# A change to a kernel

A Trainium2 kernel in raw Bass. Each change is traced through the code before it is run; then its result is given, and at the end why.

## The inputs

From the reference program:

~~~python
kernel_name = 'mk_gnn_preln_d4_gnn_r32_7e534f'
~~~

The reference program's inputs, by name, type and shape:

~~~text
x: float32 [3125, 128]
src: int32 [50000]
dst: int32 [50000]
edge_attr_32: float32 [50000, 32]
edge_attr_64: float32 [50000, 64]
edge_type_5: int32 [50000]
node_type_3: int32 [3125]
L0_gnn_We: float32 [3, 64, 128]
L0_gnn_be: float32 [3, 128]
L0_gnn_W1: float32 [3, 128, 128]
L0_gnn_b1: float32 [3, 128]
L0_gnn_W2: float32 [3, 128, 128]
L0_gnn_b2: float32 [3, 128]
L0_gnn_gamma: float32 [3, 128]
L0_gnn_beta: float32 [3, 128]
L1_gnn_WQ: float32 [5, 128, 128]
L1_gnn_WK: float32 [5, 128, 128]
L1_gnn_WV: float32 [5, 128, 128]
L1_gnn_a_vec: float32 [256]
L2_gnn_W_Q: float32 [3, 8, 16, 16]
L2_gnn_W_K: float32 [3, 8, 16, 16]
L2_gnn_W_V: float32 [3, 8, 16, 16]
L2_gnn_W_edge: float32 [5, 8, 16, 16]
L2_gnn_mu: float32 [8, 5]
L2_gnn_W_out: float32 [128, 128]
L2_gnn_b_out: float32 [128]
L2_gnn_ln1_g: float32 [128]
L2_gnn_ln1_b: float32 [128]
L2_gnn_W1: float32 [128, 512]
L2_gnn_b1: float32 [512]
L2_gnn_W2: float32 [512, 128]
L2_gnn_b2: float32 [128]
L2_gnn_ln2_g: float32 [128]
L2_gnn_ln2_b: float32 [128]
L3_gnn_W1: float32 [128, 288]
L3_gnn_b1: float32 [128]
L3_gnn_W2: float32 [128, 128]
L3_gnn_b2: float32 [128]
L3_gnn_Wu: float32 [128, 128]
L3_gnn_bu: float32 [128]
L3_gnn_gamma: float32 [128]
L3_gnn_beta: float32 [128]
~~~

## The kernel

This version passes the check below. Parts that the changes do not touch are left out, as marked.

~~~python
from contextlib import ExitStack
import numpy as np
import concourse.bass as bass
from concourse import mybir
F32 = mybir.dt.float32
I32 = mybir.dt.int32
BF16 = mybir.dt.bfloat16
U8 = mybir.dt.uint8
ALU = mybir.AluOpType
ACT = mybir.ActivationFunctionType
DVE, PE = mybir.EngineType.DVE, mybir.EngineType.PE
AX = mybir.AxisListType.X
P = 128
N, E, D = 3125, 50000, 128
NBLK = (N + P - 1) // P
NPAD = NBLK * P
# ... lines 17 to 21 left out
EP, EC = 125, 400
# ... lines 23 to 26 left out
SC = 8
FILL = 13
SPARE = 2 * SC * P
HEAD = 16
# ... lines 31 to 40 left out
LN_EPS = 1e-5
GRP = (NBLK + 3) // 4
NA = 18
# ... lines 44 to 46 left out
def build(nc, a, out):
    ctx = ExitStack()
    with ctx:
# ... lines 50 to 57 left out
        tab0 = dram("table_gine", [NPAD, D])
# ... lines 59 to 74 left out
        X = sb("X", [P, NBLK, D])
        HA = sb("HA", [P, NBLK * (D + W2N)])
        H, AG = HA[:, 0:NPAD].rearrange("p (b d) -> p b d", b=NBLK), HA[:, NPAD:NBLK * (D + W2N)]
# ... lines 78 to 101 left out
        stat = sb("stat", [P, 4, 32])
        lnst = sb("lnst", [P, NBLK, 6])
        pcol = sb("pcol", [P, 2])
        wt = sb("wt", [P, 1300])
        bc = sb("bc", [P, 4, D])
# ... lines 107 to 110 left out
        T = [aren[:, i * NPAD:(i + 1) * NPAD] for i in range(5)]
        slotr = sb("slotr", [P, 2, SC], I32)
# ... lines 113 to 115 left out
        ln_var, ln_std = sem("variance_ready"), sem("deviation_ready")
        w_in = sem("weights_in")
        t_out = sem("table_out")
# ... lines 119 to 122 left out
        rows_ch = sem("records_chain")
        rank_sem, trs_sem = sem("places_chain"), sem("tr_score_chain")
        bn_done = sem("feature_statistics")
        outs_set, cent, rstd_set = sem("layer_out_set"), sem("node_rows_set"), sem("inverse_deviation_set")
        resets_in = [sem(f"reset_rows_in{h}") for h in range(4)]
        dve_made, pe_made, act_made = sem("dve_made"), sem("pe_made"), sem("act_made")
        (x_padded, h_ready, slot_fields, ends_set, ends_taken, relv_set, kq_set, sc_set, seg_in, seg_set, gm_set, comb_in, mr_set, mw_cleared, kron_cleared, node_parts) = range(1, 17)
        (rows_turned, ends_turned, relv_ps, kq_ps, sc_turned, seg_back, rel_sums, tr_sums) = range(1, 9)
        (dst_rows, src_rows, key_rows, ends_copied, seg_exp, comb_exp) = range(1, 7)
        rowsd_out = sem("slot_rows_out")
        rel_in = [sem(f"rel_values_in{h}") for h in range(4)]
        rel_out = [sem(f"rel_values_out{h}") for h in range(4)]
        drin = [sem(f"dst_rows_in{h}") for h in range(4)]
        srin = [sem(f"lookup_rows_in{h}") for h in range(4)]
        values_in = [sem(f"slot_values_in{h}") for h in range(4)]
# ... lines 138 to 144 stand in the diff
            def __init__(self, eng):
                self.eng, self.n = eng, 0
            def to(self, stage):
                upto = STAGES.index(stage) + 1
                assert upto > self.n, stage
                while self.n < upto:
                    self.n += 1
                    self.eng.drain()
                    self.eng.sem_inc(joined, 1)
                    self.eng.wait_ge(joined, 5 * self.n)
        class Chain:
            def __init__(self, eng, s):
                self.eng, self.s, self.n, self.base = eng, s, 0, 0
            def __call__(self, ins):
                self.n += 1
                ins.then_inc(self.s, 1)
                self.eng.wait_ge(self.s, self.base + self.n)
            def loop(self, start, stop, body, step=1):
# ... lines 163 to 166 left out
                with self.eng.Fori(start + step, stop, step) as i:
# ... lines 168 to 198 left out
        def run(eng, stages, of=0, head=0):
            deep = max(lag for lag, _ in stages)
# ... lines 201 to 208 left out
            with eng.Fori(lead, NB // 4) as r:
# ... lines 210 to 213 left out
        def halves(eng, body, n):
# ... lines 215 to 217 left out
            with eng.Fori(2, n // 2) as i:
# ... lines 219 to 222 left out
        def blocks_of(eng, which, t):
            _, values = nc.values_load_multi_w_load_instructions(
# ... lines 225 to 227 left out
        class Sems:
            def __init__(self, p, *names, gath=False, ea=False):
                self.of = {n: sem(f"{p}_{n}") for n in names}
# ... lines 231 to 234 left out
        qg = Sems("gine", "edge", "onehot", "added", "relu", "sums", "acc", gath=True, ea=True)
# ... lines 236 to 241 left out
        qp = Sems("mp", "onehot", "onehotT", "node", "added", "relu", "sums", "acc", gath=True, ea=True)
# ... lines 243 to 253 left out
        cum = aren[0:EP, 0:NBLK * EC].rearrange("p (b c) -> p b c", b=NBLK)
        def spare(n, rows=EP):
            return aren[0:rows, NBLK * EC + n * EC:NBLK * EC + (n + 1) * EC]
        dsti, srci, eti, bki, slot = (spare(n).bitcast(I32) for n in (0, 1, 2, 3, 10))
        bkf, dstf, zero, slotf = (spare(n) for n in (4, 5, 7, 8))
        masks = H[0:EP, :, :].rearrange("p b d -> p (b d)").bitcast(U8)[:, 0:NBLK * EC].rearrange("p (b c) -> p b c", b=NBLK)
        fields = AG[0:EP, 0:4 * EC].rearrange("p (c f) -> p c f", f=4)
        iota_t, nbf = score[:, 0:NT], score[:, NT:2 * NT]
        recb = T[2][:, 0:2 * SC * REC].rearrange("p (h c r) -> p h c r", h=2, c=SC)
# ... lines 263 to 268 left out
        cnt, prefix, tot, nt_f = (stat[:, q, 0:NBLK] for q in range(4))
# ... lines 270 to 312 left out
        Xf = X[:, :, :].rearrange("p b d -> p (b d)")
# ... lines 314 to 325 left out
        Hf = HA[:, 0:NPAD]
        W_out, W_1, W_2 = wt[:, 0:D], wt[:, D:D + FF], wt[:, D + FF:D + 2 * FF]
        bout_row, ln2b_row = wt[:, D + 2 * FF:2 * D + 2 * FF], tri[:, :]
        MW = T[4][:, 1600:1600 + 5 * D]
        mp_rows = T[4][:, 1600 + 5 * D:1600 + 8 * D].rearrange("p (q d) -> p q d", q=3)
        W_c = MW[:, 3 * D:4 * D]
        W2m, b2c, b2wide = flat_msg[:, 0:D], flat_msg[0:NBLK, D:2 * D], small2[:, 3, 0:NBLK]
        KR = score[0:33, 0:NPAD]
        DG = gm[:, :, :, :].rearrange("p a b c -> p (a b c)")[0:33, 0:P]
        hidden = [v[:, 0:2048].rearrange("p (c n) -> p c n", c=4) for v in (oh[:, :, :, :].rearrange("p a b d -> p (a b d)"), flat_ring)]
        in_w = {}
        def layer(l):
            return 3 * D * (l % 2), 2 * (l % 2), 2 * (l % 2)
        sum_at = 0
# ... lines 340 to 346 stand in the diff
        kept_at = scaled_dve[2] + NBLK - NA
        elu_at = kept_at + GRP
        hr_at = elu_at + GRP
        hs_dve, hs_act = hr_at + NBLK, FREE0 + 2 * GRP
        def group_blocks(z):
            return range(4 * z, min(NBLK, 4 * z + 4))
        def group_units(z):
            return range(2 * z, min(-(-NBLK // 2), 2 * z + 2))
        def unit_blocks(u):
            return range(2 * u, min(NBLK, 2 * u + 2))
        def table_counts():
            full, free, made = {}, {}, {}
            f, a, d = FULL0, hs_act + NA, hs_dve + NBLK - NA
            for i in range(GRP + 2):
# ... lines 361 to 377 left out
        def tail_counts():
            full, free, made = {}, {}, {}
            f, a, d = FULL1, FREE1, DVE1
            for i in range(GRP + 1):
                if i < GRP:
                    f, a, d = f + 1, a + 1, d + 1
                    full["mean", i], free["mean", i], made["mean", i] = f, a, d
# ... lines 385 to 390 left out
            a, d = a + NA, d + GRP + 2 * NBLK - NA
# ... lines 392 to 405 left out
            a, d = a + NBLK, d + 3 * NBLK + GRP - NA
            free["s3"], made["node"] = a, d
            a, d = a + NA, d + GRP
# ... lines 409 to 431 left out
        def scaled_upto(eng, n, which):
            eng.wait_ge(pn_free, tfree[which] + min(n, NA))
            if n > NA:
                eng.wait_ge(cent, tmade[which] + n - NA)
        def h_scaled(eng, n):
            eng.wait_ge(pn_free, hs_act + min(n, NA))
            if n > NA:
                eng.wait_ge(cent, hs_dve + n - NA)
# ... lines 440 to 445 left out
        def blocks_scaled(eng, n, l):
            eng.wait_ge(pn_free, scaled_act[l] + min(n, NA))
            if n > NA:
                eng.wait_ge(cent, scaled_dve[l] + n - NA)
        def per_block(v):
            return v.unsqueeze(2).to_broadcast([P, NBLK, D])
        def per_feature(v):
            return v.unsqueeze(1).to_broadcast([P, NBLK, D])
        block = ctx.enter_context(nc.Block())
        @block.sync
        def _(sp):
            join = Join(sp)
            w = [0]
            def load(dst, src, **how):
                w[0] += 16
                sp.dma_start(dst, src, **how).then_inc(w_in, 16)
            def landed():
                sp.wait_ge(w_in, w[0])
            def rowbc(q, src):
                load(bc[:, q, :], src.rearrange("(a d) -> a d", a=1).to_broadcast([P, D]))
            def column(j, src):
                load(col[:, j:j + 1], src.rearrange("(d a) -> d a", a=1))
            def table(tab, src, n):
                sp.dma_start(tab.rearrange("(b p) d -> p b d", p=P), src).then_inc(t_out, 16)
                sp.wait_ge(t_out, 16 * n)
            sp.dma_start(dsti, a["dst"].rearrange("(p c) -> p c", p=EP)).then_inc(el_in, 16)
            sp.dma_start(srci, a["src"].rearrange("(p c) -> p c", p=EP)).then_inc(el_in, 16)
            sp.dma_start(eti, a["edge_type_5"].rearrange("(p c) -> p c", p=EP)).then_inc(el_in, 16)
            sp.wait_ge(dve_made, x_padded)
            load(X[:, 0:NBLK - 1, :], a["x"][0:(NBLK - 1) * P, :].rearrange("(b p) d -> p b d", p=P))
            load(X[0:LASTROWS, NBLK - 1, :], a["x"][(NBLK - 1) * P:N, :])
            def layer_weights(l):
                o, c, r = layer(l)
                load(wt[0:EA, o:o + D], a["L0_gnn_We"][l])
                load(wt[EA:EA + 1, o:o + D], a["L0_gnn_be"][l].rearrange("(a d) -> a d", a=1))
                load(wt[:, o + D:o + 2 * D], a["L0_gnn_W1"][l])
                load(wt[:, o + 2 * D:o + 3 * D], a["L0_gnn_W2"][l])
                column(c, a["L0_gnn_b1"][l])
                column(c + 1, a["L0_gnn_b2"][l])
                if l < 2:
                    column(4 + l, a["L0_gnn_beta"][l])
                rowbc(r, a["L0_gnn_gamma"][l])
                rowbc(r + 1, a["L0_gnn_beta"][l])
                in_w[l] = w[0]
            landed()
            sp.wait_ge(cst2, 3)
            rv = rec[0:NT * P, :].rearrange("(g p s) r -> g p s r", p=P, s=FILL)
            for g in range(NT // FILL):
                sp.dma_start(rv[g], fillb).then_inc(fill_out, 16)
            sp.wait_ge(fill_out, 16 * (NT // FILL))
            sp.wait_ge(el_in, 48)
            join.to("slots")
            e64 = a["edge_attr_64"].rearrange("(p c) d -> p c d", p=EP)
            e32 = a["edge_attr_32"].rearrange("(p c) d -> p c d", p=EP)
            def rows_in(i, h, k):
                if late(k, 2):
                    sp.wait_ge(scat[h], i * (16 * SC))
                sp.dma_start(recb[0:EP, h, :, 0:EA], e64[:, bass.ds(k * SC, SC), :]).then_inc(att_in[h], 16)
                sp.dma_start(recb[0:EP, h, :, EA:EA + EB], e32[:, bass.ds(k * SC, SC), :]).then_inc(att_in[h], 16)
# ... lines 505 to 520 stand in the diff
                    for n, (b0, b1) in enumerate(CHUNKS):
                        blocks_scaled(sp, b1, l - 1)
                        sp.dma_start(tab0.rearrange("(b p) d -> p b d", p=P)[:, b0:b1, :], T3[0][:, b0:b1, :]).then_inc(t_out, 16)
                if l == 1:
                    layer_weights(2)
                def slots_in(t):
                    if t.late(4):
                        sp.wait_ge(qs["moved"], t.n - 3)
                    sp.dma_start(recin[:, t.s4], rt[:, bass.ds(t.k * B, B), :]).then_inc(rin[t.s4], 16)
                def attrs(t):
                    if t.late(2):
                        sp.wait_ge(qg["edge"], t.n - 1)
                    if l == 0:
                        sp.wait_ge(rout[t.h], t.i * 16 + 16)
                    sp.dma_start(ear[0:EA, t.h, :], eat[bass.ds(t.k, 1), 0:EA, :].rearrange("a p c -> p (a c)")).then_inc(qg.ea[t.h], 16)
# ... lines 536 to 552 left out
            join.to("rel_vectors")
# ... lines 554 to 581 left out
            for z in range(GRP + 1):
                if z < GRP:
                    for b in group_blocks(z):
                        sp.wait_ge(pn_free, free["qv", b // 2])
                        sp.dma_start(t2b[b][:, :, 1, :], T3[4][:, b, :].unsqueeze(1).to_broadcast([P, NREL, D])).then_inc(t_out, 16)
# ... lines 587 to 593 left out
            sp.wait_ge(t_out, 16 * (7 + NBLK))
            join.to("tr_values")
# ... lines 596 to 627 left out
            join.to("tr_zero")
# ... lines 629 to 638 left out
            for z in range(GRP):
                sp.wait_ge(pn_free, tfree["tab", z])
                sp.dma_start(by_group(z, t3v), by_group(z, T3[0])).then_inc(t_out, 16)
# ... lines 642 to 647 left out
            for z0, z1 in ((0, 3), (3, 5), (5, 6)):
                sp.wait_ge(cent, tmade["out"] + z1)
                sp.dma_start(ov[:, 4 * z0:4 * z1, :], X[:, 4 * z0:4 * z1, :]).then_inc(fin, 16)
            sp.wait_ge(cent, tmade["out"] + GRP)
            sp.dma_start(out[(NBLK - 1) * P:N, :], X[0:LASTROWS, NBLK - 1, :]).then_inc(fin, 16)
            sp.wait_ge(fin, 64)
        @block.gpsimd
        def _(pool):
            join = Join(pool)
# ... lines 657 to 659 left out
            pool.memset(T[2][:, 0:2 * SC * REC], 0.0).then_inc(cst, 1)
            pool.iota(slotr[:, :, :], pattern=[[SC * P, 2], [P, SC]], base=NT * P, channel_multiplier=1).then_inc(cst, 1)
# ... lines 662 to 671 left out
            join.to("slots")
            def scatter(i, h, k):
                pool.wait_ge(rec_rdy, k + 1)
                pool.sem_inc(pool_go, 1)
                for c in range(SC):
                    pool.indirect_dma_start(
                        out=rec[:, :], out_offset=bass.IndirectOffsetOnAxis(ap=slotr[:, h, c:c + 1], axis=0),
                        in_=recb[:, h, c, :], in_offset=None).then_inc(scat[h], 16)
            halves(pool, scatter, EC // SC)
            def gathers(q, free, table, width, idx, of=0, first=False):
                for k in range(NB):
                    n = k + of * NB
                    if first:
                        pool.wait_ge(qs["fields"], 4 * k + 4)
                    if n >= 4:
                        pool.wait_ge(q[free], n - 3)
                    for j in range(B):
                        pool.indirect_dma_start(
# ... lines 690 to 697 stand in the diff
            pool.wait_ge(rows_out[0], 16 * 13)
            pool.wait_ge(rows_out[1], 16 * 12)
            for k in range(NB):
                if k >= 4:
                    pool.wait_ge(qa.gath[k % 4], 16 * B * (k // 4))
                if k >= DEEP:
                    pool.wait_ge(rel_out[k % 4], 16 * ((k - DEEP) // 4 + 1))
                for j in range(B):
                    pool.indirect_dma_start(
                        out=vdeep[:, k % DEEP, j, :], out_offset=None, in_=tab1[:, :],
                        in_offset=bass.IndirectOffsetOnAxis(ap=idx5[:, k * B + j:k * B + j + 1], axis=0)).then_inc(qa.gath[k % 4], 16)
            join.to("tr_values")
            for k in range(NB):
                if k >= 4:
                    pool.wait_ge(qm["scores"], k - 3)
                    pool.wait_ge(values_out[k % 4], 16 * (k // 4))
                for j in range(B):
                    pool.indirect_dma_start(
                        out=kvring[:, k % 4, j, :], out_offset=None, in_=tab2[:, :],
                        in_offset=bass.IndirectOffsetOnAxis(ap=idx5[:, k * B + j:k * B + j + 1], axis=0)).then_inc(qm.gath[k % 4], 16)
            join.to("tr_zero")
            pool.wait_ge(t_out, 16 * (7 + NBLK + GRP))
            gathers(qp, "added", tab3, D, idx1)
        @block.vector
        def _(dve):
            join = Join(dve)
            ch = Chain(dve, dve_ch)
            V = nc.vector
# ... lines 726 to 762 stand in the diff
            ch(V.tensor_copy(iota_t, idx5[:, 0:NT]))
            ch(V.tensor_copy(iota_n[:, :], idx5[:, 0:P]))
            ch(V.tensor_copy(iota_b[:, :], idx5[:, 0:P]))
            ch(V.memset(X[:, NBLK - 1, :], 0.0))
            ch(V.memset(ear[EA:EA + 1, :, :], 1.0))
            dve.sem_inc(dve_made, 1)
            ch(V.memset(zero, 0.0))
            ch(V.memset(slotf, 0.0))
            ch(V.memset(nbf, 0.0))
            ch(V.memset(idx1[:, :], 0))
            ch(V.memset(idx5[:, :], 0))
            dve.wait_ge(el_in, 48)
            ch(V.tensor_single_scalar(bki, dsti, 7, ALU.arith_shift_right))
            ch(V.tensor_copy(bkf, bki))
            ch(V.tensor_copy(dstf, dsti))
# ... lines 778 to 790 left out
            ch(V.tensor_copy(cnt[0:EP], cum[:, :, EC - 1]))
            dve.sem_inc(cnt_rdy, 1)
# ... lines 793 to 800 left out
            ch(tt(wst, wend, nt_f, ALU.subtract))
# ... lines 802 to 804 left out
            dve.sem_inc(cnt_rdy, 1)
# ... lines 806 to 809 left out
            join.to("slots")
            def build_rows(i, h, k):
                dve.wait_ge(att_in[h], i * 32 + 32)
                if late(k, 2):
                    dve.wait_ge(scat[h], i * (16 * SC))
                V.tensor_scalar(slotr[0:EP, h, :], slot[:, bass.ds(k * SC, SC)], 0.0, None, ALU.add).then_inc(rows_ch, 1)
                V.tensor_scalar(recb[0:EP, h, :, EA + EB:REC], fields[:, bass.ds(k * SC, SC), :], 0.0, None,
                                ALU.add).then_inc(rows_ch, 1)
                dve.wait_ge(rows_ch, k * 2 + 2)
                dve.sem_inc(rec_rdy, 1)
            def beside():
                for b in range(NBLK):
                    ch(V.scalar_tensor_tensor(nbf, iota_t, wend[:, b:b + 1], nbf, ALU.is_ge, ALU.add))
                    if b % 5 == 4:
                        yield
# ... lines 825 to 831 stand in the diff
            for k in range(HEAD):
                build_rows(k // 2, k % 2, k)
                next(other, None)
            for _ in other:
                pass
# ... lines 837 to 843 stand in the diff
                if late(n, depth):
                    dve.wait_ge(used, n - (depth - 1))
                if made is qg["onehot"] and t.of == 0:
                    dve.wait_ge(qs["fields"], t.n * 4 + 4)
                numbers = iota_ps if made is qg["onehot"] else iota_n[:, :]
                tt(buf[:, t.s4 % depth], numbers.unsqueeze(1).to_broadcast([P, B, P]),
                   dl[:, bass.ds(t.k * B, B)].unsqueeze(2).to_broadcast([P, B, P]), ALU.is_equal).then_inc(made, 1)
            def onehots(made, used, buf, count=lambda t: t.n):
                def body(t):
                    for _ in range(3):
                        yield
                    onehot(made, used, buf, t, count)
                return body
            def accumulate(q, t, dst, src, op=ALU.add):
                blocks = blocks_of(dve, DVE, t)
                for j in range(B):
                    if t.late(1) or j:
                        dve.wait_ge(q["acc"], t.n * B + j)
                    o = dst(blocks[j])
                    tt(o, o, src(j), op).then_inc(q["acc"], 1)
                    yield
# ... lines 865 to 869 left out
            def sort_keys(t):
# ... lines 871 to 877 left out
                yield
                sort.done()
                sort.step(V.tensor_scalar(key, key, float(P), iota_p, ALU.mult, ALU.add))
                yield
                sort.done()
                dve.sem_inc(qs["keys"], 1)
            def sort_places(t):
# ... lines 885 to 887 left out
                yield
                dve.wait_ge(rank_sem, t.n * 2 + 1)
                V.reduce_sum(small3[:, t.s4, 0:B], keyT[:, t.h], AX).then_inc(rank_sem, 1)
                yield
# ... lines 892 to 896 left out
            def sort_fields(t):
                dve.wait_ge(qs["moved"], t.n + 1)
                f = ps[:, 5, t.h * 64:t.h * 64 + 4 * B].rearrange("p (j c) -> p j c", j=B)
                for dst, c in ((idx1, 0), (dl, 1), (et, 2), (idx5, 3)):
                    V.tensor_scalar(dst[:, bass.ds(t.k * B, B)], f[:, :, c], 0.0, None, ALU.add).then_inc(qs["fields"], 1)
            def acc_gine(t):
                dve.wait_ge(qg["sums"], t.n + 1)
                if t.of == 0:
                    yield from accumulate(qg, t, into(H, D), lambda j: ps[:, 2 + t.h, j * P:(j + 1) * P])
                else:
                    yield from accumulate(qg, t, into(XL, D), lambda j: ps[:, 4 + t.s4, j * P:(j + 1) * P])
            def add_gine(t):
                dve.wait_ge(qg.gath[t.s4], t.u * (16 * B) + 16 * B)
                dve.wait_ge(qg["edge"], t.n + 1)
                if t.late(2):
                    dve.wait_ge(qg["relu"], t.n - 1)
                tt(mraw[:, t.h], ps[:, 2 * t.h if t.of else 0, :].rearrange("p (j d) -> p j d", j=B), ring[:, t.s4, :, 0:D], ALU.add).then_inc(qg["added"], 1)
            def slot_rows():
# ... lines 915 to 919 left out
                ch(V.scalar_tensor_tensor(CODE, CODE, float(NREL), et[:, :], ALU.mult, ALU.add))
                ch(V.scalar_tensor_tensor(key, dl[:, :], 8.0, et[:, :], ALU.mult, ALU.add))
                dve.sem_inc(dve_made, 1)
                ch(V.memset(NEK, 1.0))
                dve.wait_ge(act_made, key_rows)
                kr = keyR.rearrange("p (g s) -> p g s", g=NG4)
                ch(tt(NEK[:, :, 1:P], kr[:, :, 1:P], kr[:, :, 0:P - 1], ALU.not_equal))
                ch(V.memset(NED, 1.0))
                ch(tt(NED[:, :, 1:P], row16[:, 1, :, 1:P], row16[:, 1, :, 0:P - 1], ALU.not_equal))
                ch(V.tensor_scalar(RSD, NED[:, :, 0:P], -4 * BIG, None, ALU.mult))
                dve.sem_inc(dve_made, 1)
                ch(V.tensor_scalar(RST.rearrange("p (g s) -> p g s", g=NG4), NEK[:, :, 0:P], -4 * BIG, None, ALU.mult))
                ch(V.tensor_scalar(dl_end[:, :], dl[:, :], 1.0, None, ALU.add))
                dve.wait_ge(pe_made, ends_turned)
# ... lines 934 to 952 stand in the diff
                dve.sem_inc(rstd_set, 1)
            def gine_norm(l):
                o, c, r = layer(l)
                mean, rstd = stat[:, 0, 0:NBLK], stat[:, 3, 0:NBLK]
                if l < 2:
                    o1 = layer(l + 1)[0]
                    if l == 1:
                        dve.wait_ge(w_in, in_w[2])
                    ch(tt(wt[EA:EA + 1, o1:o1 + D], wt[EA:EA + 1, o1:o1 + D], bc[EA:EA + 1, r + 1, :], ALU.add))
                else:
                    ch(tt(X[:, :, :], X[:, :, :], per_feature(bc[:, r + 1, :]), ALU.add))
                for g in range(NG):
                    dve.wait_ge(pn_full, out_at[l] + g + 1)
                    V.tensor_scalar(T[3][:, g * G:(g + 1) * G], ps[:, OUT_BANK[g % 4], 0:G], col[:, c + 1:c + 2], 0.0,
                                    ALU.add, ALU.max).then_inc(outs_set, 1)
                for b in range(NBLK):
                    if b % 4 == 0:
                        dve.wait_ge(pn_full, back_at[l] + b // 4 + 1)
                    V.bn_stats(lnst[:, b, :], out_block(b)).then_inc(bn_done, 1)
                feature_sums()
                if l:
                    dve.wait_ge(t_out, 16 * (1 + len(CHUNKS) * (l - 1 if l > 1 else 0)))
                for b in range(NBLK):
                    V.scalar_tensor_tensor(T3[0][:, b, :], out_block(b), mean[:, b:b + 1], bc[:, r, :], ALU.subtract, ALU.mult).then_inc(cent, 1)
                    if b == 5:
                        inverse_deviation()
                if l < 2:
                    for b in range(NA, NBLK):
                        dve.wait_ge(cent, cent_at[l] + b + 1)
                        V.tensor_scalar(T3[0][:, b, :], T3[0][:, b, :], rstd[:, b:b + 1], None, ALU.mult).then_inc(cent, 1)
                    return
                for b in range(NBLK + 2):
                    if b < NBLK:
                        dve.wait_ge(cent, cent_at[l] + b + 1)
                        V.scalar_tensor_tensor(X[:, b, :], T3[0][:, b, :], rstd[:, b:b + 1], X[:, b, :], ALU.mult, ALU.add).then_inc(cent, 1)
                    if b >= 2:
                        dve.wait_ge(cent, added_at + b - 1)
                        V.bn_stats(lnst[:, b - 2, :], X[:, b - 2, :]).then_inc(bn_done, 1)
            def rel_features():
                mean, rstd = stat[:, 0, 0:NBLK], stat[:, 3, 0:NBLK]
                feature_sums()
                for b in range(NBLK):
                    V.tensor_scalar(H[:, b, :], X[:, b, :], mean[:, b:b + 1], 0.0, ALU.subtract, ALU.max).then_inc(cent, 1)
                    if b == 5:
                        inverse_deviation()
                for b in range(NA, NBLK):
                    dve.wait_ge(cent, h_at + b + 1)
                    V.tensor_scalar(H[:, b, :], H[:, b, :], rstd[:, b:b + 1], None, ALU.mult).then_inc(cent, 1)
                dve.wait_ge(pe_made, relv_ps)
                ch(V.tensor_copy(wt[:, RELV:RELV + 2 * NREL], ps[:, 7, 0:2 * NREL]))
                dve.sem_inc(dve_made, 1)
# ... lines 1004 to 1021 left out
            join.to("rel_vectors")
            def split(parts, src, rest):
                ch(V.tensor_copy(parts[0], src))
                ch(tt(rest, src, parts[0], ALU.subtract))
                ch(V.tensor_copy(parts[1], rest))
                ch(tt(parts[2], rest, parts[1], ALU.subtract))
# ... lines 1028 to 1038 left out
            dve.sem_inc(dve_made, 1)
# ... lines 1040 to 1059 left out
            dve.sem_inc(dve_made, 1)
# ... lines 1061 to 1063 left out
            ch(tt(XR[:, 1], ps[0:GT, 0, :], FR[:, 1:513], ALU.subtract))
            ch(V.tensor_scalar(KE, dl[:, :], 0.0, -BIG, ALU.is_lt, ALU.mult))
            ch(tt(S_, S_, KE, ALU.add))
            ch(tt(XR[:, 0], FR[:, 0:512], FR[:, 1:513], ALU.subtract))
            ch(V.scalar_tensor_tensor(XR[:, 0], XR[:, 0], 0.0, RST, ALU.min, ALU.add))
            dve.sem_inc(dve_made, 1)
# ... lines 1070 to 1074 left out
            dve.sem_inc(dve_made, 1)
# ... lines 1076 to 1087 left out
            dve.sem_inc(dve_made, 1)
# ... lines 1089 to 1106 left out
            ch(tt(m_t, m_t, m_run, ALU.subtract))
            ch(tt(f_t[:, :, 1:NT], m_run[:, :, 0:NT - 1], m_run[:, :, 1:NT], ALU.subtract))
            ch(V.memset(f_t[:, :, 0:1], 0.0))
            ch(V.scalar_tensor_tensor(f_t, f_t, 0.0, restart, ALU.min, ALU.add))
            dve.sem_inc(dve_made, 1)
# ... lines 1112 to 1115 left out
            for b0 in range(0, NBLK, 5):
                _, at = nc.values_load_multi_w_load_instructions(
# ... lines 1118 to 1122 left out
            ch(V.reciprocal(MR[:, :, NREL:], MR[:, :, NREL:]))
            split([MRP[:, :, :, i, :] for i in range(3)], MR[:, :, :].rearrange("p b (c r) -> p b c r", c=2),
                  rest.rearrange("p (b c r) -> p b c r", b=NBLK, c=2))
            dve.sem_inc(dve_made, 1)
# ... lines 1127 to 1137 left out
            def pair_logits(t):
# ... lines 1139 to 1145 left out
                yield
                ch_w.done()
                dve.sem_inc(qa["picked"], 1)
                ch_w.step(V.reduce_sum(small3[:, t.s4, 0:4 * B].rearrange("p (j c) -> p j c", j=2 * B),
                                       pick2[:, u].rearrange("p (j c x) -> p j c x", j=2 * B, c=2), AX))
                yield
                ch_w.done()
                ch_w.step(tt(x, S_[:, bass.ds(t.k * B - B, 2 * B)], m, ALU.subtract))
                yield
                ch_w.done()
                dve.sem_inc(qa["logits"], 1)
# ... lines 1157 to 1160 left out
            def pair_weights(t):
# ... lines 1162 to 1165 left out
                yield
# ... lines 1167 to 1181 left out
            for z in range(GRP + 1):
# ... lines 1183 to 1187 left out
                if z:
                    dve.wait_ge(cent, elu_at + z)
                    for b in group_blocks(z - 1):
                        V.bn_stats(lnst[:, b, :], X[:, b, :]).then_inc(bn_done, 1)
            feature_sums()
            for b in range(NBLK):
                V.tensor_scalar(H[:, b, :], X[:, b, :], stat[:, 0, b:b + 1], 0.0, ALU.subtract, ALU.max).then_inc(cent, 1)
                if b == 5:
                    inverse_deviation()
            for b in range(NA, NBLK):
                dve.wait_ge(cent, hr_at + b + 1)
                V.tensor_scalar(H[:, b, :], H[:, b, :], stat[:, 3, b:b + 1], None, ALU.mult).then_inc(cent, 1)
# ... lines 1200 to 1217 left out
            ch(tt(H[:, :, :], H[:, :, :], per_feature(bout_row), ALU.add))
            ch(tt(X[:, :, :], X[:, :, :], per_feature(ln2b_row), ALU.add))
# ... lines 1220 to 1237 left out
            def acc_max(n):
                def body(t):
# ... lines 1240 to 1246 left out
                    yield
                    ch_acc.done()
                    ch_acc.step(tt(cand, got[:, :, 0:n], miss.to_broadcast([P, B, n]), ALU.add))
                    yield
                    ch_acc.done()
                    yield from accumulate(qm, t, into(MX, n), lambda j: cand[:, j, :], ALU.max)
                return body
            def acc_pair(q, agg, w):
                def body(t):
                    dve.wait_ge(q["sums"], t.n + 1)
                    yield from accumulate(q, t, into(agg, w), lambda j: ps[:, 4 + 2 * t.h + j // 2, (j % 2) * 256:(j % 2) * 256 + w])
                return body
            join.to("tr_values")
            ch(V.memset(MW[:, 0:D], 0.0))
            dve.sem_inc(dve_made, 1)
            ch(V.tensor_copy(iota_ps, iota_n[:, :]))
            ch_tr = Steps(dve, trs_sem, 3)
            def tr_score(t):
# ... lines 1265 to 1271 left out
                yield
                ch_tr.done()
                ch_tr.step(V.reduce_sum(s.rearrange("p (g a) -> p g a", a=1), mraw[:, t.h].rearrange("p j (g d) -> p (j g) d", d=HD), AX))
                yield
                ch_tr.done()
                dve.sem_inc(qm["scores"], 1)
                ch_tr.step(V.tensor_scalar(score[:, bass.ds(t.k * (B * NHEAD), B * NHEAD)], s, 0.0, None, ALU.add))
                yield
# ... lines 1280 to 1283 left out
            join.to("tr_zero")
# ... lines 1285 to 1291 left out
            def tr_logit(t):
# ... lines 1293 to 1299 left out
                yield
                ch_tl.done()
                dve.sem_inc(qt["picked"], 1)
                ch_tl.step(tt(small3[:, t.s4, 0:B * NHEAD], score[:, bass.ds(t.k * (B * NHEAD), B * NHEAD)], own, ALU.subtract))
                yield
                ch_tl.done()
                dve.sem_inc(qt["logits"], 1)
# ... lines 1307 to 1315 left out
            ch(tt(bc[:, 2, :], bc[:, 2, :], bc[:, 1, :], ALU.add))
# ... lines 1317 to 1319 left out
            ch(V.reciprocal(rden, rden))
# ... lines 1321 to 1325 left out
            def rows_plus(which, ready, at_count, dst, src, bank):
                for z in range(GRP + 1):
                    if z < GRP:
                        at, n = turned_group(z)
                        dve.wait_ge(pn_full, tfull[ready, z])
                        which(dst[:, at], src[:, at], ps[:, bank(z), 0:n]).then_inc(cent, 1)
                    if z:
                        dve.wait_ge(cent, at_count + z)
                        for b in group_blocks(z - 1):
                            V.bn_stats(lnst[:, b, :], dst[:, b * D:(b + 1) * D]).then_inc(bn_done, 1)
                feature_sums()
            def centre(src, gamma):
                for b in range(NBLK):
                    V.scalar_tensor_tensor(T3[0][:, b, :], src[:, b, :], stat[:, 0, b:b + 1], gamma, ALU.subtract, ALU.mult).then_inc(cent, 1)
# ... lines 1340 to 1344 left out
            centre(T3[3], bc[:, 0, :])
            for b in range(NA, NBLK):
                dve.wait_ge(cent, tmade["c1"] + b + 1)
                V.tensor_scalar(T3[0][:, b, :], T3[0][:, b, :], stat[:, 3, b:b + 1], None, ALU.mult).then_inc(cent, 1)
            for z in range(GRP):
                scaled_upto(dve, min(NBLK, 4 * z + 4), "s1")
                n = len(group_blocks(z))
                tt(by_group(z, T3[2]), by_group(z, T3[0]), bc[:, 2, :].unsqueeze(1).to_broadcast([P, n, D]), ALU.add).then_inc(cent, 1)
            ch(V.memset(KR, 0.0))
            dve.sem_inc(dve_made, 1)
# ... lines 1355 to 1362 left out
            centre(T3[3], bc[:, 3, :])
            for z in range(GRP + 1):
                if z < GRP:
                    dve.wait_ge(pn_free, tfree["s2"] + min(NBLK, 4 * z + 4))
                    tt(by_group(z, X), by_group(z, X), by_group(z, T3[0]), ALU.add).then_inc(cent, 1)
                if z:
                    dve.wait_ge(cent, tmade["x2"] + z)
                    for b in group_blocks(z - 1):
                        V.bn_stats(lnst[:, b, :], X[:, b, :]).then_inc(bn_done, 1)
            feature_sums()
            for b in range(NBLK):
                V.tensor_scalar(H[:, b, :], X[:, b, :], stat[:, 0, b:b + 1], 0.0, ALU.subtract, ALU.max).then_inc(cent, 1)
                if b == 5:
                    inverse_deviation()
            for b in range(NA, NBLK):
                dve.wait_ge(cent, tmade["c3"] + b + 1)
                V.tensor_scalar(H[:, b, :], H[:, b, :], stat[:, 3, b:b + 1], None, ALU.mult).then_inc(cent, 1)
# ... lines 1380 to 1387 left out
            dve.sem_inc(dve_made, 1)
            ch(tt(X[:, :, :], X[:, :, :], per_feature(mp_rows[:, 1, :]), ALU.add))
# ... lines 1390 to 1395 left out
            def mp_add(t):
                dve.wait_ge(qp.gath[t.s4], t.u * (16 * B) + 16 * B)
                dve.wait_ge(qp["node"], t.n + 1)
                if t.late(2):
                    dve.wait_ge(qp["relu"], t.n - 1)
# ... lines 1401 to 1407 left out
            for z in range(GRP):
                dve.wait_ge(pn_free, tfree["s4"] + min(NBLK, 4 * z + 4))
                tt(by_group(z, X), by_group(z, X), by_group(z, T3[0]), ALU.add).then_inc(cent, 1)
        @block.scalar
        def _(act):
            join = Join(act)
            A = nc.scalar
            pn = [0]
            norms = [0]
            def evac(dst, func, bias=0.0, n=1, width=None):
                act.wait_ge(pn_full, FULL1 + pn[0] + 1)
                src = ps[:, 2 * (pn[0] % 2), 0:width]
                A.activation(dst, src, func, bias=bias).then_inc(pn_free, 1)
                pn[0] += 1
            def turned(dst):
                for g in range((NBLK + 3) // 4):
                    n = min(4, NBLK - 4 * g) * P
                    evac(dst[:, g * 512:g * 512 + n], ACT.Copy, width=n)
                act.wait_ge(pn_free, FREE1 + pn[0])
            def product(dst, func, bias):
                for g in range(NG):
                    evac(dst[:, g * G:(g + 1) * G], func, bias, width=G)
                act.wait_ge(pn_free, FREE1 + pn[0])
            def root():
                norms[0] += 1
                act.wait_ge(ln_var, norms[0])
                A.activation(stat[:, 2, 0:NBLK], stat[:, 1, 0:NBLK], ACT.Sqrt).then_inc(ln_std, 1)
# ... lines 1435 to 1437 left out
            join.to("slots")
            root()
            def relu(q):
                def body(t):
# ... lines 1442 to 1444 left out
                    A.activation(msg[:, t.s4, :, 0:D], mraw[:, t.h], ACT.Relu).then_inc(q["relu"], 1)
                return body
            def attrs_out(t):
                act.wait_ge(qs["moved"], t.n + 1)
                if t.late(2):
                    act.wait_ge(rout[t.h], t.i * 16)
                A.activation(eato[:, t.h, :], ps[0:EAB, 4, :], ACT.Copy).then_inc(qs["attr_sb"], 1)
                act.wait_ge(qs["attr_sb"], t.n + 1)
                act.dma_start(eat[bass.ds(t.k, 1), :, :].rearrange("a p c -> p (a c)"), eato[:, t.h, :]).then_inc(rout[t.h], 16)
            def copy_rows():
                act.wait_ge(pe_made, rows_turned)
                for w in range(2):
                    A.activation(row16[:, w].rearrange("p g s -> p (g s)"), ps[0:GT, 4 + w, :], ACT.Copy).then_inc(act_made, 1)
                A.activation(keyR, ps[0:GT, 6, :], ACT.Copy).then_inc(act_made, 1)
                act.wait_ge(pe_made, ends_turned)
                A.activation(ENDE, ps[:, 7, 0:NT], ACT.Copy).then_inc(act_made, 1)
            for l in range(3):
# ... lines 1462 to 1468 stand in the diff
                    for z in range(GRP):
                        at, n = turned_group(z)
                        act.wait_ge(pn_full, sum_at + z + 1)
                        A.activation(T[1][:, at], ps[:, z, 0:n], ACT.Copy).then_inc(pn_free, 1)
                else:
                    run(act, [(2, relu(qg))], l)
                o, c, r = layer(l)
                for g in range(NG):
                    act.wait_ge(pn_full, hid_at[l] + g + 1)
                    A.activation(T[2][:, g * G:(g + 1) * G], ps[:, HID_BANK[g % 4], 0:G], ACT.Relu, bias=col[:, c:c + 1]).then_inc(pn_free, 1)
                root()
                if l == 2:
                    break
                act.wait_ge(rstd_set, l + 1)
                for b in range(NA):
                    act.wait_ge(cent, cent_at[l] + b + 1)
                    A.activation(T3[0][:, b, :], T3[0][:, b, :], ACT.Copy, scale=stat[:, 3, b:b + 1]).then_inc(pn_free, 1)
# ... lines 1486 to 1491 left out
            for b in range(NA):
                act.wait_ge(cent, h_at + b + 1)
                A.activation(H[:, b, :], H[:, b, :], ACT.Copy, scale=stat[:, 3, b:b + 1]).then_inc(pn_free, 1)
            join.to("rel_vectors")
# ... lines 1496 to 1553 left out
            for b in range(NA):
                act.wait_ge(cent, hr_at + b + 1)
                A.activation(H[:, b, :], H[:, b, :], ACT.Copy, scale=stat[:, 3, b:b + 1]).then_inc(pn_free, 1)
# ... lines 1557 to 1584 left out
            join.to("tr_values")
# ... lines 1586 to 1596 left out
            join.to("tr_zero")
# ... lines 1598 to 1609 left out
            for z in range(GRP):
                at, n = turned_group(z)
                act.wait_ge(pn_full, tfull["mean", z])
# ... lines 1613 to 1618 left out
            def scale(buf, count, upto):
                root()
                act.wait_ge(rstd_set, norms[0] - 1)
                for b in range(upto):
                    act.wait_ge(cent, count + b + 1)
                    A.activation(buf[:, b, :], buf[:, b, :], ACT.Copy, scale=stat[:, 3, b:b + 1]).then_inc(pn_free, 1)
            scale(T3[0], tmade["c1"], NA)
# ... lines 1626 to 1636 left out
            scale(H, tmade["c3"], NA)
# ... lines 1638 to 1651 left out
            run(act, [(0, mp_rows_in), (4, relu(qp))])
# ... lines 1653 to 1660 left out
        def _(pe):
            join = Join(pe)
# ... lines 1663 to 1669 left out
            def turn(src, cols=None):
                for g in range((NBLK + 3) // 4):
                    s = group()
                    for j in range(min(4, NBLK - 4 * g)):
                        o = ps[:, s, j * P:(j + 1) * P] if cols is None else ps[0:1, s, j * P:(j + 1) * P]
                        ins = M.transpose(o, src(4 * g + j), ident[:, :])
                    ins.then_inc(pn_full, 1)
            def turn_all(t):
                turn(lambda b: t[:, b, :])
            def product(*terms):
                for g in range(NG):
                    s = group()
                    for n, (w, x) in enumerate(terms):
                        ins = M.matmul(ps[:, s, 0:G], w, x[:, g * G:(g + 1) * G], start=(n == 0), stop=(n == len(terms) - 1))
                    ins.then_inc(pn_full, 1)
            def turned_back(t):
                turn(lambda b: t[:, b * P:(b + 1) * P])
            pe.wait_ge(cst, 8)
# ... lines 1688 to 1694 stand in the diff
                    pe.wait_ge(q[ready], t.n + 1)
                    if taken:
                        if t.late(1):
                            pe.wait_ge(q[taken], t.n * 2)
                    elif t.late(2):
                        pe.wait_ge(q["acc"], t.n * B - B)
                    for j in range(B):
                        x = rhs(t, j) if rhs else msg[:, t.s4, j, 0:w]
                        ins = M.matmul(out_of(t, j), oh[:, t.s4, j, :], x, start=True, stop=True)
                    ins.then_inc(q["sums"], 1)
                return body
            def edge_terms(t):
                pe.wait_ge(qg.ea[t.h], t.i * 16 + 16)
                if t.of or t.late(1):
                    pe.wait_ge(qg["added"], t.n - (1 if t.of else 0))
# ... lines 1710 to 1733 left out
            def sums_T(t):
                pe.wait_ge(qg["onehot"], t.n + 1)
                pe.wait_ge(qg["relu"], t.n + 1)
# ... lines 1737 to 1740 left out
            def gine_products(l):
                o, c, r = layer(l)
                src = T[1] if l == 0 else AG[:, 0:NPAD]
                for g in range(NG):
# ... lines 1745 to 1748 left out
                    M.matmul(ps[:, HID_BANK[g % 4], 0:G], wt[:, o + D:o + 2 * D], src[:, g * G:(g + 1) * G], start=True, stop=True).then_inc(pn_full, 1)
# ... lines 1750 to 1770 left out
            for l in range(3):
# ... lines 1772 to 1782 left out
                if l == 0:
                    pe.wait_ge(qs["attr_sb"], NB)
                    for z in range(GRP):
                        for b in range(4 * z, min(NBLK, 4 * z + 4)):
                            ins = M.transpose(out_block(b), H[:, b, :], ident[:, :])
# ... lines 1788 to 1791 left out
                for z in range(GRP):
                    n = min(NBLK, 4 * z + 4)
                    pe.wait_ge(cent, cent_at[l] + n)
# ... lines 1795 to 1805 left out
            for z in range(GRP):
                n = min(NBLK, 4 * z + 4)
                pe.wait_ge(cent, cent_at[2] + n)
                blocks_scaled(pe, n, 2)
                for b in range(4 * z, n):
                    ins = M.transpose(out_block(b), H[:, b, :], ident[:, :])
                ins.then_inc(pn_full, 1)
            join.to("rel_vectors")
# ... lines 1814 to 1867 left out
            def keep_busy(n, w):
                for _ in range(n):
# ... lines 1870 to 1909 left out
            def turn_maxima(t):
# ... lines 1911 to 1913 left out
                pe.sem_inc(pe_go, 1)
# ... lines 1915 to 1948 left out
            for i in range(GRP + 2):
                if i < GRP:
# ... lines 1951 to 1953 left out
                    for b in group_blocks(i):
                        ins = M.transpose(ps[:, i % 2, (b % 4) * P:(b % 4) * P + P], H[:, b, :], ident[:, :])
# ... lines 1956 to 1985 left out
            join.to("tr_values")
            run(pe, [(8, max_sums), (2, max_lookups), (4, turn_scores), (6, turn_maxima)])
            join.to("tr_zero")
# ... lines 1989 to 1999 left out
            def tr_into(t):
                pe.wait_ge(qt["onehot"], t.n + 1)
                pe.wait_ge(qt["messages"], t.n + 1)
                pe.sem_inc(pe_go, 1)
# ... lines 2004 to 2016 left out
            for i in range(GRP + 1):
                if i < GRP:
                    pe.wait_ge(cent, tmade["mean", i])
# ... lines 2020 to 2022 left out
                if i:
                    z = i - 1
                    pe.wait_ge(pn_free, tfree["mean", z])
# ... lines 2026 to 2059 left out
            for i in range(GRP + 1):
                if i < GRP:
# ... lines 2062 to 2064 left out
                    for b in group_blocks(i):
                        ins = M.transpose(ps[:, i % 2, (b % 4) * P:(b % 4) * P + P], H[:, b, :], ident[:, :])
# ... lines 2067 to 2111 left out
_INS = ["x", "src", "dst", "edge_attr_32", "edge_attr_64", "edge_type_5", "node_type_3",
# ... lines 2113 to 2119 left out
def kernel(**inputs):
    import concourse.bacc as _bacc
    from concourse.bass_utils import run_bass_kernel_spmd as _run
# ... lines 2123 to 2134 left out
~~~

## The check

Each version is built for the chip and then run in the instruction-level simulator with its race detector on. The run must end, and the outputs must be finite and agree with the reference within bounds. A version can fail by a data race, a semaphore race, a deadlock, NaN or inf, wrong values, a read of memory that it has not written, or a refusal by the build. The simulator fills memory that was never written with NaN and refuses most reads of bytes that still belong to an earlier tile. The race detector takes semaphore waits and drains, with what follows from them, as order. Queue order serves between TensorE's matmuls and transposes, except in the row-tile case below; on another engine it does not order a compute instruction's write after an earlier compute instruction's read, whatever the distance. It also counts as data races, when nothing orders them, two engines on one PSUM bank and 32-partition quadrant, reads included; two matmuls from different row tiles of one tiling mode into one bank and quadrant; and two Pool instructions in which different Q7 cores both read or both write the same 16 partitions, the cores being counted from each operand's start partition. A wait on an engine's compute instruction covers its earlier compute instructions. Most reads of SBUF or PSUM bytes last written under another tensor's name are refused, padding included.

## Change 1, to the kernel above

~~~diff
--- before.py
+++ after.py
@@ -138,7 +138,7 @@
         values_out = [sem(f"slot_values_out{h}") for h in range(4)]
         weight_set, vt_ps = sem("att_weight_set"), sem("value_rows_in_psum")
         nt_ps, nt_free = sem("node_terms_in_psum"), sem("node_terms_taken")
-        STAGES = (["slots", "records"]
+        STAGES = (["slots"]
                   + ["rel_vectors", "tr_values"]
                   + ["tr_zero"])
         class Join:
@@ -340,7 +340,7 @@
         hid_at, out_at, back_at, xt_at = ([GRP + l * (2 * NG + 2 * GRP) + o for l in range(3)] for o in (0, NG, 2 * NG, 2 * NG + GRP))
         hid_done, scaled_act, xt_done = ([GRP + l * (NG + NA + GRP) + o for l in range(3)] for o in (0, NG, NG + NA))
         FULL0, FREE0 = xt_at[2] + GRP, xt_done[2]
-        cent_at = [l * (2 * NBLK - NA) for l in range(3)]
+        cent_at = [2 * NBLK + l * (2 * NBLK - NA) for l in range(3)]
         added_at = cent_at[2] + NBLK
         h_at = cent_at[2] + 2 * NBLK
         scaled_dve = [cent_at[0] + NBLK, cent_at[1] + NBLK, h_at + NBLK]
@@ -505,16 +505,17 @@
             for k in range(HEAD + 4):
                 rows_in(k // 2, k % 2, k)
             sp.wait_ge(dve_made, h_ready)
-            table(tab0, H, 1)
-            layer_weights(0)
-            layer_weights(1)
-            with sp.Fori(HEAD // 2 + 2, EC // SC // 2) as i:
+            sp.dma_start(tab0.rearrange("(b p) d -> p b d", p=P), H).then_inc(t_out, 16)
+            for l in range(2):
+                layer_weights(l)
+                for k in range(HEAD + 4 + 2 * l, HEAD + 6 + 2 * l):
+                    rows_in(k // 2, k % 2, k)
+            with sp.Fori(HEAD // 2 + 4, EC // SC // 2) as i:
                 for h in range(2):
                     rows_in(i, h, i * 2 + h)
             landed()
             for h in range(2):
                 sp.wait_ge(scat[h], 16 * SC * (EC // SC // 2))
-            join.to("records")
             rt = rec[0:NT * P, :].rearrange("(t p) r -> p t r", p=P)
             for l in range(3):
                 if l:
@@ -690,8 +691,6 @@
                             out=ring[:, k % 4, j, 0:width], out_offset=None, in_=table[:, :],
                             in_offset=bass.IndirectOffsetOnAxis(ap=idx[:, k * B + j:k * B + j + 1], axis=0)).then_inc(q.gath[k % 4], 16)
             for l in range(3):
-                if l == 0:
-                    join.to("records")
                 pool.wait_ge(t_out, 16 * (1 + len(CHUNKS) * l))
                 gathers(qg, "added", tab0, D, idx1, l, l == 0)
             join.to("rel_vectors")
@@ -726,37 +725,19 @@
             norms = [0]
             def tt(o, x, y, op):
                 return V.tensor_tensor(o, x, y, op)
-            def norm(src, dst, relu=False, gb=False):
-                for _ in norm_parts(src, dst, relu, gb):
-                    pass
-            def norm_parts(src, dst, relu=False, gb=False):
-                for b in range(NBLK):
-                    V.bn_stats(lnst[:, b, :], src[:, b, :]).then_inc(bn_done, 1)
+            def feature_sums():
                 dve.wait_ge(bn_done, NBLK * (norms[0] + 1))
                 m0, v0, m1, v1 = (lnst[:, :, c] for c in (1, 2, 4, 5))
                 mean, var, gap = (stat[:, q, 0:NBLK] for q in (0, 1, 2))
-                yield
                 ch(tt(mean, m0, m1, ALU.add))
                 ch(tt(gap, m0, m1, ALU.subtract))
                 ch(tt(var, v0, v1, ALU.add))
                 ch(tt(gap, gap, gap, ALU.mult))
-                ch(V.tensor_scalar(mean, mean, 0.5, None, ALU.mult))
                 ch(V.scalar_tensor_tensor(var, gap, D / 4, var, ALU.mult, ALU.add))
                 ch(V.tensor_scalar(var, var, 1.0 / D, LN_EPS, ALU.mult, ALU.add))
-                yield
-                ch(tt(dst, src, per_block(mean), ALU.subtract))
-                yield
                 norms[0] += 1
                 dve.sem_inc(ln_var, 1)
-                dve.wait_ge(ln_std, norms[0])
-                ch(V.reciprocal(stat[:, 3, 0:NBLK], stat[:, 2, 0:NBLK]))
-                if relu:
-                    ch(V.scalar_tensor_tensor(dst, dst, 0.0, per_block(stat[:, 3, 0:NBLK]), ALU.max, ALU.mult))
-                else:
-                    ch(tt(dst, dst, per_block(stat[:, 3, 0:NBLK]), ALU.mult))
-                if gb:
-                    ch(tt(dst, dst, per_feature(bc[:, 0, :]), ALU.mult))
-                    ch(tt(dst, dst, per_feature(bc[:, 1, :]), ALU.add))
+                ch(V.tensor_scalar(mean, mean, 0.5, None, ALU.mult))
             dve.wait_ge(cst, 8)
             dve.wait_ge(cst2, 3)
             ch(V.tensor_copy(iota_p, iota_pi))
@@ -825,7 +806,20 @@
                 ch(V.tensor_scalar(nbf, nbf, float(NBLK - 1), None, ALU.min))
                 ch(V.tensor_copy(nb[:, :], nbf))
                 yield
-                yield from norm_parts(X[:, :, :], H[:, :, :], relu=True)
+                for b in range(NBLK):
+                    V.bn_stats(lnst[:, b, :], X[:, b, :]).then_inc(bn_done, 1)
+                yield
+                feature_sums()
+                yield
+                for b in range(NBLK):
+                    V.tensor_scalar(H[:, b, :], X[:, b, :], stat[:, 0, b:b + 1], 0.0, ALU.subtract, ALU.max).then_inc(cent, 1)
+                yield
+                dve.wait_ge(ln_std, norms[0])
+                ch(V.reciprocal(stat[:, 3, 0:NBLK], stat[:, 2, 0:NBLK]))
+                dve.wait_ge(cent, NBLK)
+                for b in range(NBLK):
+                    V.tensor_scalar(H[:, b, :], H[:, b, :], stat[:, 3, b:b + 1], None, ALU.mult).then_inc(cent, 1)
+                dve.wait_ge(cent, 2 * NBLK)
                 dve.sem_inc(dve_made, 1)
                 yield
             other = beside()
@@ -837,7 +831,6 @@
             with dve.Fori(HEAD // 2, EC // SC // 2) as i:
                 for h in range(2):
                     build_rows(i, h, i * 2 + h)
-            join.to("records")
             def onehot(made, used, buf, t, count):
                 depth = buf.shape[1]
                 n = count(t)
@@ -934,19 +927,6 @@
                 ch(tt(dl_end[:, :], dl_end[:, :], ps[:, 4, 0:NT], ALU.mult))
                 dve.sem_inc(dve_made, 1)
                 ch(V.tensor_scalar(dl_end[:, :], dl_end[:, :], -1.0, None, ALU.add))
-            def feature_sums():
-                dve.wait_ge(bn_done, NBLK * (norms[0] + 1))
-                m0, v0, m1, v1 = (lnst[:, :, c] for c in (1, 2, 4, 5))
-                mean, var, gap = (stat[:, q, 0:NBLK] for q in (0, 1, 2))
-                ch(tt(mean, m0, m1, ALU.add))
-                ch(tt(gap, m0, m1, ALU.subtract))
-                ch(tt(var, v0, v1, ALU.add))
-                ch(tt(gap, gap, gap, ALU.mult))
-                ch(V.scalar_tensor_tensor(var, gap, D / 4, var, ALU.mult, ALU.add))
-                ch(V.tensor_scalar(var, var, 1.0 / D, LN_EPS, ALU.mult, ALU.add))
-                norms[0] += 1
-                dve.sem_inc(ln_var, 1)
-                ch(V.tensor_scalar(mean, mean, 0.5, None, ALU.mult))
             def inverse_deviation():
                 dve.wait_ge(ln_std, norms[0])
                 ch(V.reciprocal(stat[:, 3, 0:NBLK], stat[:, 2, 0:NBLK]))
@@ -1462,7 +1442,6 @@
                 if l == 1:
                     copy_rows()
                 if l == 0:
-                    join.to("records")
                     run(act, [(3, attrs_out), (8, relu(qg))], l)
                     for h in range(2):
                         act.wait_ge(rout[h], 16 * (NB // 2))
@@ -1688,7 +1667,6 @@
             pe.wait_ge(cnt_rdy, NBLK + 1)
             M.matmul(ps[0:EP, 0, 0:NBLK], tri[0:EP, 0:EP], cnt[0:EP], start=True, stop=True)
             M.matmul(ps[:, 1, 0:NBLK], ones[0:EP, :], cnt[0:EP], start=True, stop=True).then_inc(cnt_ps, 1)
-            join.to("records")
             def sums(q, w, out_of, ready="relu", rhs=None, taken=None):
                 def body(t):
                     pe.wait_ge(q["onehot"], t.n + 1)
~~~

### Trace

1. The diff, hunk by hunk.
- `STAGES` loses "records", so the `joined` thresholds of later stages fall by 5.
- `cent_at` gains 2·NBLK = 50, which shifts the waits on `cent`.
- SP: the `tab0` store loses its `t_out` wait. `layer_weights(0)` and `layer_weights(1)` are interleaved with `rows_in` k = 20..23, the `Fori` starts at 12, and the join is removed. Touches `wt`, `col`, `bc`, `recb`, `w_in`.
- Pool: join removed before the gine gathers.
- DVE: `norm` and `norm_parts` are removed and `feature_sums` moves up.
- DVE `beside`: a per-block norm of X into H, with `bn_done`, `cent`, `ln_std` and `stat`.
- DVE: join removed after the `build_rows` loop.
- DVE: the old `feature_sums` definition is deleted.
- ACT: join removed at l = 0.
- PE: join removed after the count matmuls.

2. Joins. All five engines drop "records". `Join.to` now counts slots = 5, rel_vectors = 10, tr_values = 15 and tr_zero = 20 on every engine, so the barrier counts agree.

3. `cent` arithmetic. NBLK = 25, and `beside` adds 25 + 25 increments, leaving `cent` = 50 = `cent_at[0]`. Layer 0 adds 25 + (25 − 18) = 32, giving `cent_at[1]` = 82 and `cent_at[2]` = 114. `added_at`, `h_at`, `scaled_dve`, `kept_at`, `elu_at`, `hr_at` and `hs_dve` all derive from these. `DVE1` is defined in lines left out. On the printed lines the shift is carried through.

4. The new norm.
- `feature_sums` waits for `bn_done` ≥ 25 at `norms[0]` = 0.
- Each `ch` step waits on its own completion, so `var` is complete before `dve.sem_inc(ln_var, 1)`, and `mean` is complete before the centring.
- ACT's `root()` writes `stat[:, 2]` after `ln_var` ≥ 1, when the reads of `gap` are over. DVE meanwhile touches only `stat[:, 0]`.
- The reciprocal follows `ln_std` ≥ 1, and the scaling follows `cent` ≥ 25.
- `h_ready` follows `cent` ≥ 50.
- max(x − mean, 0)·rstd is the old formula. The operands are fp32 SBUF with one pointer scalar, which is legal on VectorE.
- H aliases `masks`, whose last use lies before `join.to("slots")`, which drains.

The norm is ordered and gives the same values.

5. `rows_in` indices. EC // SC = 50 chunks. The head covers k = 0..19, the interleaved part k = 20, 21 (l = 0) and 22, 23 (l = 1). `Fori(12, 25)` covers k = 24..49. Each chunk is issued once.
- Chunk 20 waits for `scat[0]` ≥ 10·128, which needs chunk 18 scattered.
- DVE builds 16 head chunks with the parts of `beside` between them, which raises `h_ready` on the way, then loops from k = 16. SP has issued chunks up to 19 before it waits for `h_ready`. Chunks 18 and 19 wait for `scat` ≥ 9·128, which means chunks 16 and 17 scattered, and DVE builds those only in its `Fori`.
- DVE raises `h_ready` without needing anything that SP issues behind its wait for it, and `att_in` for chunks 16 and 17 needs only chunks 14 and 15 scattered.

No cycle arises, and this head part is unchanged.

6. The `tab0` store, read side. Pool keeps `pool.wait_ge(t_out, 16 * (1 + len(CHUNKS) * l))`, which is 16 at l = 0. The gathers therefore read `tab0` only after the store has landed.

7. The `tab0` store, source side. The DMA reads H, and `acc_gine` with `t.of == 0` accumulates `into(H, D)`, so it writes H. The question is whether that write is ordered after the DMA's read. `acc_gine` waits on `qg["sums"]`, which follows `relu`, then `added`, then `qg.gath`. Those gathers were issued after Pool's `t_out` ≥ 16. The chain orders the write after the read.

8. `t_out` increments. SP no longer waits for the first 16 before it issues the l = 1 chunk stores. The question is whether a wait for 16 could be met by a later store. Those stores follow `blocks_scaled(sp, b1, 0)`, which follows layer 0's output and hence Pool's wait for 16. The first 16 is established before any later increment.

9. What the join gave: the records. SP still executes `landed()` and `sp.wait_ge(scat[h], 16 * SC * 25)` = 3200 for both halves before `slots_in` reads `rt`. By then all scatters are complete, which covers all `build_rows` writes through `rec_rdy`. `sort_fields` waits on `qs["moved"]`, and the gathers wait on `qs["fields"]` with `first` set. `attrs_out` waits on `moved`, and `slots_in` writes the `recin` that `moved` consumes. If the left-out PE stages wait on `rin`, all of that lies behind SP's final waits.

10. What the join gave: the weights. The join also carried `landed()` to PE, DVE and ACT.
- `edge_terms` waits on `qg.ea`, which SP increments through DMAs issued after `landed()`. We in `wt` is therefore ordered.
- `gine_products`, the ACT bias `col[:, c:c + 1]` and `gine_norm`'s `bc` reads all come after the layer-0 pipeline, which depends on those same DMAs.

The weight reads close by transitivity.

11. What the join gave: work that starts at once. After "slots", PE, ACT and DVE can now begin the l = 0 pipeline while the scatter is still running.
- DVE's own earlier work is its `build_rows` loop, and each trip ends with `dve.wait_ge(rows_ch, k * 2 + 2)`. All DVE reads of `slot` and `fields` are complete when the loop ends.
- The scatter of the last chunks, 48 and 49, may still be reading `recb` (in `T[2]`, 2·8·REC columns) and `slotr`. DVE never waits for `scat` = 3200 itself.
- The question is whether any first stage writes over `T[2]` without a wait that leads to SP. `onehot` at l = 0 waits for `qs["fields"]` ≥ 4. `add_gine` waits on gathers, and ACT's write of `T[2]` comes after `hid_at`. All of these lie behind SP.
- The first waits of `sort_keys` and `sort_places`, the DVE set-up before `run` (lines 1004 to 1021), PE lines 1710 to 1782 and the layouts at lines 243 to 312 are left out.

No printed instruction writes those bytes unordered.

12. PSUM. The count matmuls into banks 0 and 1 wait on `cnt_rdy` and signal `cnt_ps`. DVE consumes the counts before its own `join.to("slots")`. `edge_terms` writes bank 0 only after `qg.ea`, which follows `scat` = 3200, hence `rec_rdy` = 50 and every earlier chained DVE read. The banks are handed over in order.

13. `ear[EA]` ones, and the memsets of `idx1` and `idx5`, are chained DVE writes before "slots". That join still drains them for all readers.

14. Weighing. The counts on `joined`, `cent`, `t_out`, `att_in` and `scat` agree on the printed lines, and the rewritten norm is ordered. The riskiest new accesses come from the l = 0 pipeline starting without a barrier: DVE's accumulation into H against the unwaited store, and writes near `recb` against the last scatters. The first is closed by `pool.wait_ge(t_out, 16 * (1 + len(CHUNKS) * l))` through the gather chain. The second is closed by `sp.wait_ge(scat[h], 16 * SC * (EC // SC // 2))` ahead of `slots_in`. The remaining risk is a data race from an omitted set-up instruction that relied on the join. The forecast is a pass.

Verdict before the run: it passes the check (chance of passing: 62 in 100).

### Result

The version deadlocked.

~~~text
DeadlockException: Deadlock detected!
simulate(): machine quiescent with 40 timeline(s) still parked — deadlock:
  core 0 I-10832: parked on SemWait { wait: SyncWait { sync_type: semaphore, id: 100, ant_name: Some("joined"), wait_mode: sem_ge_imm, wait_value: Some(5), wait_reg: None }, receive_overhead_ns: 11 }
  core 0 I-19681: parked on SemWait { wait: SyncWait { sync_type: semaphore, id: 100, ant_name: Some("joined"), wait_mode: sem_ge_imm, wait_value: Some(5), wait_reg: None }, receive_overhead_ns: 4 }
  core 0 I-2032: parked on SemWait { wait: SyncWait { sync_type: semaphore, id: 100, ant_name: Some("joined"), wait_mode: sem_ge_imm, wait_value: Some(5), wait_reg: None }, receive_overhead_ns: 8 }
  core 0 I-21669: parked on SemWait { wait: SyncWait { sync_type: semaphore, id: 228, ant_name: Some("sort_keys"), wait_mode: sem_ge_imm, wait_value: Some(1), wait_reg: None }, receive_overhead_ns: 29 }
[cut]
~~~

## Trying a fix

Three printed timelines are parked on `joined` at 5, the "slots" barrier; a fourth waits for `sort_keys` at 1. The list is cut. SP, Pool, DVE and ACT each call `join.to("slots")`. PE has no such printed call: its `join.to("records")`, starting from `self.n` = 0, ran two rounds and so supplied the "slots" arrival too. The change deleted that line, so `joined` stops at 4. PE goes on into its layer-0 pipeline, where it is likely the `sort_keys` waiter; DVE raises `sort_keys` only behind its own "slots" wait, which closes the cycle. Steps 2 and 12 took a PE arrival for granted. The repair must supply one PE increment and wait at "slots". The deleted line's place, behind the count matmuls that signal `cnt_ps`, is right: DVE needs those counts before it joins. The other four engines keep their calls.

~~~diff
--- before.py
+++ after.py
@@ -1668,4 +1668,5 @@
             M.matmul(ps[0:EP, 0, 0:NBLK], tri[0:EP, 0:EP], cnt[0:EP], start=True, stop=True)
             M.matmul(ps[:, 1, 0:NBLK], ones[0:EP, :], cnt[0:EP], start=True, stop=True).then_inc(cnt_ps, 1)
+            join.to("slots")
             def sums(q, w, out_of, ready="relu", rhs=None, taken=None):
                 def body(t):
~~~

PE's arrival brings `joined` to 5 and frees the other engines; its next call, `join.to("rel_vectors")`, then runs only round two, with threshold 10, like theirs. The "records" barrier stays removed. The deadlock stopped the run before layer 0, so a race between the last scatters and a left-out set-up instruction, or an aliased buffer, could still show. The printed waits on `scat`, `t_out` and `fields` cover the known accesses, so a pass is likelier. Chance of passing: 83 in 100.

The patched version passed the check.

The pass confirms that PE's missing arrival was the fault, and it showed no race hidden behind the deadlock; the patched version was not run on a chip. The patch cures the fault and adds no more order than needed: "records" stays removed. It gives up only PE's running past "slots", which the kernel never allowed. That `sort_keys` is `qs["keys"]` rests on a left-out line. The change's other hunks were not tested alone. Of steps 2 and 12, only step 2 took a PE arrival for granted: step 12 names DVE's own join, and its order from the counts to `edge_terms` does not rest on PE joining.

## Why change 1 failed

The rule comes from the code: `Join.to` runs `while self.n < upto`, so one call also performs every earlier barrier that the engine skipped. Before the change this catch-up carried PE through "slots", just after the count matmuls. Without it, PE's next printed join lies after all three layers, and the wait in both directions closes on every schedule.

A chip would hang too (not run): the Trainium skill's "Debugging Trainium Hangs" lists an unsatisfiable set of semaphore waits as a cause of hangs.

The trace in hindsight. Step 2 went wrong: "`Join.to` now counts slots = 5, rel_vectors = 10, tr_values = 15 and tr_zero = 20 on every engine, so the barrier counts agree." The thresholds are right, but the step never listed the calls per engine. `assert upto > self.n` rules out a "slots" call after "records" in the passing kernel, so among the omitted lines only the few after `join = Join(pe)` could have held one. They held none: the added `join.to("slots")` would then have failed the same assert, and the patched version passed.

Steps 11 ("After "slots", PE, ACT and DVE can now begin") and 13 ("That join still drains them for all readers") inherit the error: in the failing version the barrier never completes. Step 14 repeats it in saying that the counts on `joined` agree on the printed lines. The counts in steps 3, 5 and 9 (50, 82, 114; 3200) recount correctly. The patched version passed with the rest of the change in place, so the forecast's remaining risk, a data race from an omitted set-up instruction, did not show in the check.

To carry over. When a stage is removed from a barrier helper that catches up on skipped stages, list each engine's remaining calls and check where it now increments each earlier barrier. A deleted call may have been that engine's only passage through an earlier stage.
